# A change to a kernel

A Trainium2 kernel in Tile for eight cores. Each change is traced through the code before it is run; then its result is given, and at the end why.

## The kernel

This version passes the check below. Lines that stand in the diff are not repeated here, as marked.

~~~python
# ... lines 1 to 4 stand in the diff
BF = mybir.dt.bfloat16
F32 = mybir.dt.float32
U32 = mybir.dt.uint32
AF = mybir.ActivationFunctionType
OP = mybir.AluOpType
NC = 8
S = 64
HALF = 2.0 ** -0.5
EARLY = 16
# ... lines 14 to 28 stand in the diff
            ap = ins[key].rearrange(pat, **kw)
            t = pl.tile(list(ap.shape), BF, name=name)
            q.dma_start(out=t[:], in_=ap)
            setattr(self, name, t)
        self.rows = pl.tile([12, 128], BF, name="rows")
        self.crow = pl.tile([2, 256], BF, name="crow")
        self.brow = pl.tile([128, 1024], BF, name="brow")
# ... lines 36 to 61 stand in the diff
        w(nc.sync, "Wm", "L2_cond_weight_matrix", "(m p) n -> p m n", p=128)
        w(nc.sync, "Wx", "L3_cond_Wx", "(m p) n -> p m n", p=128)
        nc.sync.dma_start(out=Wh[:], in_=ins["L3_cond_Wh"].rearrange("(m p) n -> p m n", p=128))
    def load_x(self, xin, t0):
        for b in range(2):
            self.nc.sync.dma_start(out=xin[S * b:S * b + S, :], in_=self.ins["x"][b, bass.ds(t0, S), :])
    def consts(self):
        nc, pw = self.nc, self.pl
        self.ident = ident = pw.tile([128, 128], F32, name="ident")
        nc.gpsimd.memset(ident[:], 1.0)
        nc.gpsimd.affine_select(out=ident[:], in_=ident[:], pattern=[[-1, 128]], compare_op=OP.is_equal, fill=0.0, base=0, channel_multiplier=1)
        nc.vector.tensor_copy(self.ident_bf[:], ident[:])
        warm = pw.tile([1, 2], F32, name="warm")
        nc.vector.memset(warm[:], 0.0)
        nc.scalar.activation(warm[:], warm[:], AF.Sigmoid)
    def consts2(self):
        nc, pw, ident = self.nc, self.pl, self.ident
        self.mask = mask = pw.tile([128, 8], F32, name="mask")
        nc.gpsimd.memset(mask[:], 1.0)
        nc.gpsimd.affine_select(out=mask[:], in_=mask[:], pattern=[[-16, 8]], compare_op=OP.is_ge, fill=0.0, base=0, channel_multiplier=1)
        nc.gpsimd.affine_select(out=mask[:], in_=mask[:], pattern=[[16, 8]], compare_op=OP.is_ge, fill=0.0, base=15, channel_multiplier=-1)
        self.ones = pw.tile([128, 128], BF, name="ones")
        nc.vector.memset(self.ones[:], 1.0)
        self.bsel = bsel = pw.tile([2, 128], F32, name="bsel")
        nc.gpsimd.memset(bsel[:], 1.0)
        nc.gpsimd.affine_select(out=bsel[:], in_=bsel[:], pattern=[[1, 128]], compare_op=OP.is_ge, fill=0.0, base=0, channel_multiplier=-S)
        nc.gpsimd.affine_select(out=bsel[:], in_=bsel[:], pattern=[[-1, 128]], compare_op=OP.is_ge, fill=0.0, base=S - 1, channel_multiplier=S)
        self.iot = pw.tile([128, 2, 8], F32, name="iot")
        nc.gpsimd.iota(self.iot[:], pattern=[[0, 2], [1, 8]], base=0, channel_multiplier=0, allow_small_or_imprecise_dtypes=True)
        self.sel8 = pw.tile([8, 8, 128], BF, name="sel8")
        nc.vector.tensor_copy(self.sel8[:], ident[0:8, 0:8].unsqueeze(2).to_broadcast([8, 8, 128]))
    def columns(self):
        nc, pw, ib, condT = self.nc, self.pw, self.ident_bf, self.condT
        ct = self.ps([128, 64], BF)
        for m in range(2):
            nc.tensor.transpose(ct[:, 24 + 2 * m:26 + 2 * m], self.crow[:, 128 * m:128 * m + 128], ib[0:2, 0:2])
        nc.tensor.transpose(ct[:, 0:12], self.rows[:], ib[0:12, 0:12])
        nc.vector.tensor_copy(condT[:], ct[:, 24:28].rearrange("p (m b) -> p m b", m=2))
        self.cols = pw.tile([128, 12], F32, name="cols")
        nc.vector.tensor_copy(self.cols[:], ct[:, 0:12])
    def c(self, k, i, n=1):
        return self.cols[:, self.col[k] + i:self.col[k] + i + n]
    def keys(self):
        nc, pw, condT = self.nc, self.pw, self.condT
        self.Kd = pw.tile([128, 2, 2, 16], BF, name="Kd")
        self.Vd = pw.tile([128, 2, 2, 16], BF, name="Vd")
        nc.vector.memset(self.Kd[:], 0.0)
        nc.vector.memset(self.Vd[:], 0.0)
        kvp = self.ps([128, 4, 2])
        for j in range(4):
            for m in range(2):
                nc.tensor.matmul(kvp[:, j, :], lhsT=self.Wkv[:, m, 128 * j:128 * j + 128], rhs=condT[:, m, :], start=(m == 0), stop=(m == 1))
        kvd = pw.tile([128, 4, 2], F32, name="kvd")
        off = pw.tile([128, 4], F32, name="off")
        nc.vector.tensor_sub(off[:], self.c("L0_cond_b_kv", 0, 4), self.c("L0_cond_no_op_k", 0, 4))
        nc.vector.tensor_tensor(kvd[:], kvp[:], off[:].unsqueeze(2).to_broadcast([128, 4, 2]), OP.add)
        for m in range(2):
            nc.vector.tensor_tensor(self.Kd[:, :, m, 8 * m:8 * m + 8], self.mask[:].unsqueeze(1).to_broadcast([128, 2, 8]),
                                    kvd[:, m, :].unsqueeze(2).to_broadcast([128, 2, 8]), OP.mult)
        for m in range(2):
            nc.vector.tensor_tensor(self.Vd[:, :, m, 8 * m:8 * m + 8], self.mask[:].unsqueeze(1).to_broadcast([128, 2, 8]),
                                    kvd[:, 2 + m, :].unsqueeze(2).to_broadcast([128, 2, 8]), OP.mult)
        self.v0 = pw.tile([128, 2], BF, name="v0")
        nc.vector.tensor_copy(self.v0[:], self.c("L0_cond_no_op_v", 0, 2))
    def values(self):
        nc, pw = self.nc, self.pw
        Wpr = self.Wpr
        self.PV = pw.tile([16, 2, 256], BF, name="PV")
        pv = self.ps([16, 2, 256])
        for b in range(2):
            for m in range(2):
                nc.tensor.matmul(pv[:, b, :], lhsT=self.Vd[:, b, m, :], rhs=Wpr[:, m, :], start=(m == 0), stop=(m == 1))
        nc.vector.tensor_copy(self.PV[:], pv[:])
        oc = self.ps([128, 2])
        for j in range(2):
            for m in range(2):
                nc.tensor.matmul(oc[:, j:j + 1], lhsT=Wpr[:, m, 128 * j:128 * j + 128], rhs=self.v0[:, m:m + 1], start=(m == 0), stop=(m == 1))
        self.ocol = pw.tile([128, 2], F32, name="ocol")
        nc.vector.tensor_tensor(self.ocol[:], oc[:], self.c("L0_cond_b_proj", 0, 2), OP.add)
    def utter(self):
        nc, pw, pk, condT = self.nc, self.pw, self.pk, self.condT
        up = self.ps([128, 2, 2])
        for j in range(2):
            for m in range(2):
                nc.tensor.matmul(up[:, j, :], lhsT=self.Wp2[:, m, 128 * j:128 * j + 128], rhs=condT[:, m, :], start=(m == 0), stop=(m == 1))
        lt = self.ps([128, 2], BF)
        nc.tensor.transpose(lt[:], self.lrow[:], self.ident_bf[0:2, 0:2])
        lcol = pk.tile([128, 2], F32, name="lcol")
        nc.vector.tensor_copy(lcol[:], lt[:])
        u0 = pk.tile([128, 2, 2], F32, name="u0")
        nc.vector.tensor_tensor(u0[:], up[:], lcol[:].unsqueeze(2).to_broadcast([128, 2, 2]), OP.add)
        ue = pk.tile([128, 2, 2], F32, name="ue")
        nc.scalar.activation(ue[:], u0[:], AF.Erf, scale=HALF)
        self.uT = pw.tile([128, 2, 2], BF, name="uT")
        nc.vector.scalar_tensor_tensor(self.uT[:], ue[:], 1.0, u0[:], OP.add, OP.mult)
    def utter2(self):
        nc, pw = self.nc, self.pw
        cu = self.ps([2, 256])
        for m in range(2):
            nc.tensor.matmul(cu[:], lhsT=self.uT[:, m, :], rhs=self.Wm[:, m, :], start=(m == 0), stop=(m == 1))
        self.cu = pw.tile([2, 256], F32, name="cu")
        nc.vector.tensor_scalar(self.cu[:], cu[:], 0.5, None, OP.mult)
    def router_w(self):
        nc, pw = self.nc, self.pw
        rp = self.ps([128, 2, 16], BF)
        for m in range(2):
            nc.tensor.transpose(rp[:, m, 0:8], self.rtw[:, 128 * m:128 * m + 128], self.ident_bf[0:8, 0:8])
            nc.tensor.transpose(rp[:, m, 8:16], self.rttw[:, 128 * m:128 * m + 128], self.ident_bf[0:8, 0:8])
        self.rT = pw.tile([128, 2, 8], F32, name="rT")
        rtT = pw.tile([128, 2, 8], BF, name="rtT")
        nc.vector.tensor_copy(self.rT[:], rp[:, :, 0:8])
        nc.vector.tensor_copy(rtT[:], rp[:, :, 8:16])
        tp = self.ps([2, 8])
        for m in range(2):
            nc.tensor.matmul(tp[:], lhsT=self.condT[:, m, :], rhs=rtT[:, m, :], start=(m == 0), stop=(m == 1))
        self.tb = pw.tile([2, 8], F32, name="tb")
        nc.vector.tensor_copy(self.tb[:], tp[:])
    def transposed(self, dst, blocks, eng):
        nc = self.nc
        p = self.ps([128, len(blocks), 128], BF)
        for i, blk in enumerate(blocks):
            nc.tensor.transpose(p[:, i, :], blk, self.ident_bf[:])
        if eng is nc.scalar:
            nc.scalar.copy(dst, p[:])
        else:
            eng.tensor_copy(dst, p[:])
    def fill(self, n, rhs):
        w = rhs.shape[-1]
        for _ in range(n):
            self.nc.tensor.matmul(self.junk[:, 8:8 + w], lhsT=self.ident_bf[:], rhs=rhs, start=True, stop=True, skip_group_check=True)
    def up_w(self):
        nc, pw = self.nc, self.pw
        self.s1T = pw.tile([128, 8, 128], BF, name="s1T")
        self.s3T = pw.tile([128, 8, 128], BF, name="s3T")
        self.transposed(self.s1T[:], [self.sw1[:, a, 128 * m:128 * m + 128] for a in range(4) for m in range(2)], nc.scalar)
        self.transposed(self.s3T[:], [self.sw3[:, a, 128 * m:128 * m + 128] for a in range(4) for m in range(2)], nc.vector)
    def up_w2(self):
        nc, pw = self.nc, self.pw
        self.r1T = pw.tile([128, 16, 128], BF, name="r1T")
        for i in range(2):
            self.transposed(self.r1T[:, 8 * i:8 * i + 8], [self.rw1[:, e, 128 * m:128 * m + 128] for e in range(4 * i, 4 * i + 4) for m in range(2)],
                            nc.vector if i else nc.scalar)
    def down_s(self):
        nc, pw = self.nc, self.pw
        self.s2T = pw.tile([128, 4, 256], BF, name="s2T")
        self.transposed(self.s2T[:].rearrange("p a (m d) -> p (a m) d", m=2), [self.sw2[:, m, 128 * a:128 * a + 128] for a in range(4) for m in range(2)], nc.scalar)
        self.r2T = pw.tile([128, 8, 256], BF, name="r2T")
    def down_r(self, i):
        self.transposed(self.r2T[:, 4 * i:4 * i + 4, :].rearrange("h e (a d) -> h (e a) d", a=2),
                        [self.rw2[:, e, a, :] for e in range(4 * i, 4 * i + 4) for a in range(2)], self.nc.vector if i else self.nc.scalar)
    def run(self, xin, xz, x3t, first, xzs):
        nc, pk, ib = self.nc, self.pk, self.ident_bf
        def prep(f, *a):
            if first:
                f(*a)
        prep(self.columns)
        xp = self.ps([128, 2, 128], BF)
        for m in range(2):
            nc.tensor.transpose(xp[:, m, :], xin[:, 128 * m:128 * m + 128], ib[:])
        xTb = pk.tile([128, 2, 128], BF, name="xTb")
        nc.vector.tensor_copy(xTb[:], xp[:])
        prep(self.keys)
        q = self.ps([128, 2, 128])
        for j in range(2):
# ... lines 226 to 242 stand in the diff
                nc.tensor.matmul(a[:, j, S * b:S * b + S], lhsT=self.PV[:, b, 128 * j:128 * j + 128], rhs=w1[:, S * b:S * b + S], start=True, stop=True)
        x1 = pk.tile([128, 2, 128], F32, name="x1")
        x1b = pk.tile([128, 2, 128], BF, name="x1b")
        for j in range(2):
            nc.vector.scalar_tensor_tensor(x1[:, j, :], a[:, j, :], self.ocol[:, j:j + 1], xTb[:, j, :], OP.add, OP.add)
        nc.scalar.copy(x1b[:], x1[:])
        lg = self.ps([128, 8])
# ... lines 250 to 256 stand in the diff
        nc.vector.tensor_add(se[:], s[:], self.rb[:])
        mx = pk.tile([128, 8], F32, name="mx")
        ix = pk.tile([128, 8], U32, name="ix")
        nc.vector.max(mx[:], se[:])
        nc.vector.max_index(ix[:], mx[:], se[:])
        ixf = pk.tile([128, 2], F32, name="ixf")
        nc.vector.tensor_copy(ixf[:], ix[:, 0:2])
        oh = pk.tile([128, 2, 8], F32, name="oh")
        nc.vector.tensor_tensor(oh[:], self.iot[:], ixf[:].unsqueeze(2).to_broadcast([128, 2, 8]), OP.is_equal)
        tk = pk.tile([128, 8], F32, name="tk")
        nc.vector.tensor_add(tk[:], oh[:, 0, :], oh[:, 1, :])
        ssel = pk.tile([128, 8], F32, name="ssel")
        den = pk.tile([128, 4], F32, name="den")
        nc.vector.tensor_mul(ssel[:], s[:], tk[:])
        nc.vector.reduce_sum(den[:, 0:1], ssel[:], mybir.AxisListType.X)
        nc.vector.tensor_scalar(den[:, 1:2], den[:, 0:1], 1e-9, None, OP.add)
        nc.vector.tensor_scalar(den[:, 3:4], den[:, 0:1], 1e-9, None, OP.is_gt)
        nc.vector.reciprocal(den[:, 2:3], den[:, 1:2])
        g1 = pk.tile([128, 8], F32, name="g1")
        g0 = pk.tile([128, 8], F32, name="g0")
        nc.vector.tensor_scalar(g0[:], tk[:], 0.5, None, OP.mult)
# ... lines 278 to 283 stand in the diff
                for m in range(2):
                    nc.tensor.matmul(u[:, e, :], lhsT=getattr(self, w)[:, 2 * e + m, :], rhs=x1b[:, m, :], start=(m == 0), stop=(m == 1))
        sg = pk.tile([128, 4, 128], F32, name="sg")
        nc.scalar.activation(sg[:], u1[:], AF.Sigmoid)
        t1 = pk.tile([128, 4, 128], F32, name="t1")
# ... lines 289 to 295 stand in the diff
            for e in range(4):
                for m in range(2):
                    nc.tensor.matmul(r[:, e, :], lhsT=self.r1T[:, 8 * i + 2 * e + m, :], rhs=x1b[:, m, :], start=(m == 0), stop=(m == 1))
            er = pk.tile([128, 4, 128], F32, name=f"er{i}")
            nc.scalar.activation(er[:], r[:], AF.Erf, scale=HALF)
            g = pk.tile([128, 4, 128], F32, name=f"g{i}")
            nc.vector.scalar_tensor_tensor(g[:], er[:], 1.0, r[:], OP.add, OP.mult)
            gs.append(g)
        cp = self.ps([8, 128])
# ... lines 305 to 312 stand in the diff
            for e in range(4):
                nc.tensor.matmul(cb[:, e, :], lhsT=self.sel8[:, 4 * i + e, :], rhs=combT[:], start=True, stop=True)
            nc.vector.tensor_mul(hr[:, 4 * i:4 * i + 4, :], gs[i][:], cb[:])
        for i in range(2):
            prep(self.down_r, i)
        for j in range(2):
            for e in range(4):
# ... lines 320 to 335 stand in the diff
                j = 2 * gates[i // 2] + i % 2
                nc.tensor.matmul(z[:, i, :], lhsT=self.brow[:, 128 * j:128 * j + 128], rhs=self.ones[:], start=(i == 0), stop=False, skip_group_check=True)
        for m in range(2):
            for j in range(2):
                nc.tensor.matmul(y2[:, j, :], lhsT=self.Wm[:, 2 + m, 128 * j:128 * j + 128], rhs=x2b[:, m, :], start=False, stop=(m == 1), skip_group_check=True)
        prep(self.fill, 3, x2b[:].rearrange("p m n -> p (m n)"))
        x3 = pk.tile([128, 2, 128], F32, name="x3")
        x3b = pk.tile([128, 2, 128], BF, name="x3b")
        nc.vector.tensor_tensor(x3b[:], y2[:], x2[:], OP.add)
        nc.vector.tensor_tensor(x3[:], y2[:], x2[:], OP.add)
        for z, gates in zip(zs, halves):
            for i in range(4):
                j = 2 * gates[i // 2] + i % 2
                for m in range(2):
                    nc.tensor.matmul(z[:, i, :], lhsT=self.Wx[:, m, 128 * j:128 * j + 128], rhs=x3b[:, m, :], start=False, stop=(m == 1), skip_group_check=True)
        for n, d in [(EARLY, xzs), (S, xz)]:
            if d is None:
                continue
            dst = d.rearrange("p (t k b) -> p k b t", k=8, b=2)
# ... lines 355 to 364 stand in the diff
    out = outs[0]
    pid = nc.partition_id()
    with tc.sbuf_pool(name="sb", bufs=1) as sb, tc.psum_pool(name="pz", bufs=1) as pz:
        zg = pz.tile([128, 512], F32, name="zg")
        Wh = sb.tile([128, 2, 1024], BF, name="Wh")
        ident_bf = sb.tile([128, 128], BF, name="ident_bf")
        condT = sb.tile([128, 2, 2], BF, name="condT")
        xza = sb.tile([128, S * 16], BF, name="xza")
        xzs = sb.tile([128, EARLY * 16], BF, name="xzs")
        Cs = sb.tile([128, 4], F32, name="Cs")
        x3a = sb.tile([128, 256], F32, name="x3a")
        xzb = sb.tile([128, 2 * S * 16], BF, name="xzb")
        x3b = sb.tile([128, 2 * 256], F32, name="x3b")
        exza = sb.tile([128, NC, S * 16], BF, name="exza")
        ex3a = sb.tile([128, NC, 256], F32, name="ex3a")
# ... lines 380 to 410 stand in the diff
        n = 0
        for d, m in pairs:
            n += cc.remote_dma_broadcast_einops(d[:], m[:], remote_sem=recv, repeat="R p f -> S p R f")
        cc.wait_inc(recv, n, acquire=[d[:] for d, _ in pairs])
def lstm_tiles(sb):
    G = 2 * NC
    hist = sb.tile([128, 2, G, 2, S], BF, name="hist")
# ... lines 418 to 424 stand in the diff
    FL = 480
    G = 2 * NC
    def gate_in(g):
        if g < NC:
            return xza[:] if g == 0 else exza[:, g, :]
        c, q = divmod(g - NC, 2)
        return exzb[:, NC // 2 + c, S * 16 * q:S * 16 * (q + 1)]
    def resid(g):
        if g < NC:
            return x3a[:] if g == 0 else ex3a[:, g, :]
# ... lines 435 to 524 stand in the diff
~~~

## The check

Each version is built for the chip and then run in the instruction-level simulator with its race detector on. The run must end, and the outputs must be finite and agree with the reference within bounds. A version can fail by a data race, a semaphore race, a deadlock, NaN or inf, wrong values, a read of memory that it has not written, or a refusal by the build. The simulator fills memory that was never written with NaN and refuses most reads of bytes that still belong to an earlier tile. Tile gives a tile its slot at its first write; tiles of one tag take their slots in the order in which the code first writes them, while other ready work may be reordered; a deadlock over slots is found when the kernel is built.

## Change 1, to the kernel above

~~~diff
--- before.py
+++ after.py
@@ -1,4 +1,3 @@
-import copy
 import concourse.bass as bass
 import concourse.tile as tile
 from concourse import mybir
@@ -14,15 +13,22 @@
 def input_shard_spec():
     return {}
 class Front:
-    def __init__(self, tc, ins, pl, condT, ident_bf):
-        self.tc, self.nc, self.ins, self.pl = tc, tc.nc, ins, pl
+    def __init__(self, tc, ins, pl, condT, ident_bf, banks):
+        self.tc, self.nc, self.ins, self.pl, self.pw, self.pk = tc, tc.nc, ins, pl, pl, pl
         self.condT, self.ident_bf = condT, ident_bf
-    def on(self, pw, pk, pp, py):
-        o = copy.copy(self)
-        o.pw, o.pk, o.pp, o.py = pw, pk, pp, py
-        return o
-    def ps(self, shape, dt=F32):
-        return self.pp.tile(shape, dt, name="ps")
+        self.banks, self.turn = banks, 0
+    def ps(self, shape, dt=F32, bank=None):
+        if bank is None:
+            bank = self.turn % 6
+            self.turn += 1
+        n = 1
+        for d in shape[1:]:
+            n *= d
+        t = self.banks[bank]
+        t = t[0:shape[0], 0:n] if dt == F32 else t[0:shape[0], 0:(n + 1) // 2].bitcast(dt)
+        if len(shape) == 2:
+            return t
+        return t.rearrange("p (a b) -> p a b", b=shape[2])
     def load(self, Wh, xin, t0):
         nc, ins, pl = self.nc, self.ins, self.pl
         def w(q, name, key, pat, **kw):
@@ -36,26 +42,27 @@
         self.rb = pl.tile([128, 8], BF, name="rb")
         nc.scalar.dma_start(out=self.crow[:], in_=ins["cond_1024"][:, :])
         self.load_x(xin, t0)
-        w(nc.scalar, "Wkv", "L0_cond_W_kv", "(m p) n -> p m n", p=128)
         r0 = 0
         self.col = {}
-        for k, n in [("L0_cond_b_kv", 4), ("L0_cond_no_op_k", 2), ("L0_cond_no_op_v", 2), ("L0_cond_b_q", 2), ("L0_cond_b_proj", 2)]:
+        for k, n, q in [("L0_cond_b_kv", 4, nc.scalar), ("L0_cond_no_op_k", 2, nc.scalar), ("L0_cond_no_op_v", 2, nc.gpsimd),
+                        ("L0_cond_b_q", 2, nc.gpsimd), ("L0_cond_b_proj", 2, nc.gpsimd)]:
             ap = ins[k].rearrange("(m p) -> m p", p=128) if "_b_" in k else ins[k].rearrange("a (m h) b d -> (a m b) (h d)", m=2)
-            nc.scalar.dma_start(out=self.rows[r0:r0 + n, :], in_=ap)
+            q.dma_start(out=self.rows[r0:r0 + n, :], in_=ap)
             self.col[k] = r0
             r0 += n
+        w(nc.scalar, "Wkv", "L0_cond_W_kv", "(m p) n -> p m n", p=128)
         w(nc.sync, "Wq", "L0_cond_W_q", "(m p) n -> p m n", p=128)
-        w(nc.sync, "sw1", "L1_cond_sw1", "(a p) d -> p a d", p=128)
         w(nc.sync, "Wpr", "L0_cond_W_proj", "(m p) n -> p m n", p=128)
         w(nc.gpsimd, "rtw", "L1_cond_router_w", "e d -> e d")
         w(nc.gpsimd, "rttw", "L1_cond_router_t_w", "e d -> e d")
-        w(nc.gpsimd, "lrow", "L2_cond_b_proj", "(m p) -> m p", p=128)
+        w(nc.sync, "sw1", "L1_cond_sw1", "(a p) d -> p a d", p=128)
         w(nc.sync, "sw3", "L1_cond_sw3", "(a p) d -> p a d", p=128)
         w(nc.sync, "rw1", "L1_cond_rw1", "e p d -> p e d")
-        w(nc.sync, "sw2", "L1_cond_sw2", "(a p) h -> p a h", p=128)
         nc.gpsimd.dma_start(out=self.rb[:], in_=ins["L1_cond_router_bias"].rearrange("(o e) -> o e", o=1).to_broadcast([128, 8]))
+        w(nc.gpsimd, "lrow", "L2_cond_b_proj", "(m p) -> m p", p=128)
         nc.vector.memset(self.brow[:], 0.0)
         nc.gpsimd.dma_start(out=self.brow[0:1, :], in_=ins["L3_cond_b"].rearrange("(o e) -> o e", o=1))
+        w(nc.sync, "sw2", "L1_cond_sw2", "(a p) h -> p a h", p=128)
         self.rw2 = pl.tile([128, 8, 2, 128], BF, name="rw2")
         nc.sync.dma_start(out=self.rw2[:], in_=ins["L1_cond_rw2"].rearrange("e (a p) h -> p e a h", p=128))
         w(nc.sync, "Wp2", "L2_cond_W_proj", "(m p) n -> p m n", p=128)
@@ -226,17 +233,17 @@
             for m in range(2):
                 nc.tensor.matmul(q[:, j, :], lhsT=self.Wq[:, m, 128 * j:128 * j + 128], rhs=xTb[:, m, :], start=(m == 0), stop=(m == 1))
         qT = pk.tile([128, 2, 128], BF, name="qT")
-        for j in range(2):
-            nc.scalar.activation(qT[:, j, :], q[:, j, :], AF.Identity, bias=self.c("L0_cond_b_q", j))
-        prep(self.values)
+        nc.scalar.activation(qT[:, 0, :], q[:, 0, :], AF.Identity, bias=self.c("L0_cond_b_q", 0))
+        nc.vector.tensor_scalar(qT[:, 1, :], q[:, 1, :], self.c("L0_cond_b_q", 1), None, OP.add)
         sc = self.ps([16, 128])
         for b in range(2):
             for m in range(2):
                 nc.tensor.matmul(sc[:, S * b:S * b + S], lhsT=self.Kd[:, b, m, :], rhs=qT[:, m, S * b:S * b + S], start=(m == 0), stop=(m == 1))
         w1 = pk.tile([16, 128], BF, name="w1")
         nc.scalar.activation(w1[:], sc[:], AF.Sigmoid)
+        prep(self.values)
         prep(self.router_w)
-        prep(self.utter)
+        prep(self.up_w)
         a = self.ps([128, 2, 128])
         for j in range(2):
             for b in range(2):
@@ -250,7 +257,6 @@
         nc.tensor.matmul(lg[:], lhsT=self.bsel[:], rhs=self.tb[:], start=True, stop=False)
         for m in range(2):
             nc.tensor.matmul(lg[:], lhsT=x1[:, m, :], rhs=self.rT[:, m, :], start=False, stop=(m == 1))
-        prep(self.up_w)
         s = pk.tile([128, 8], F32, name="s")
         nc.scalar.activation(s[:], lg[:], AF.Sigmoid)
         se = pk.tile([128, 8], F32, name="se")
@@ -278,6 +284,7 @@
         nc.vector.scalar_tensor_tensor(g1[:], ssel[:], den[:, 2:3], g0[:], OP.mult, OP.subtract)
         comb = pk.tile([128, 8], F32, name="comb")
         nc.vector.scalar_tensor_tensor(comb[:], g1[:], den[:, 3:4], g0[:], OP.mult, OP.add)
+        prep(self.up_w2)
         u1, u3 = self.ps([128, 4, 128]), self.ps([128, 4, 128])
         for u, w in ((u1, "s1T"), (u3, "s3T")):
             for e in range(4):
@@ -289,7 +296,7 @@
         nc.vector.tensor_mul(t1[:], sg[:], u1[:])
         hs = pk.tile([128, 4, 128], BF, name="hs")
         nc.vector.tensor_mul(hs[:], t1[:], u3[:])
-        prep(self.up_w2)
+        prep(self.down_s)
         gs = []
         for i in range(2):
             r = self.ps([128, 4, 128])
@@ -305,8 +312,7 @@
         nc.tensor.transpose(cp[:], comb[:], self.ident[:])
         combT = pk.tile([8, 128], BF, name="combT")
         nc.vector.tensor_scalar(combT[:], cp[:], 0.5, None, OP.mult)
-        prep(self.down_s)
-        y = self.py.tile([128, 2, 128], F32, name="y")
+        y = self.ps([128, 2, 128], bank=6)
         hr = pk.tile([128, 8, 128], BF, name="hr")
         for i in range(2):
             cb = self.ps([128, 4, 128])
@@ -320,16 +326,17 @@
                 nc.tensor.matmul(y[:, j, :], lhsT=self.s2T[:, e, 128 * j:128 * j + 128], rhs=hs[:, e, :], start=(e == 0), stop=False)
             for e in range(8):
                 nc.tensor.matmul(y[:, j, :], lhsT=self.r2T[:, e, 128 * j:128 * j + 128], rhs=hr[:, e, :], start=False, stop=(e == 7))
+        prep(self.utter)
         prep(self.utter2)
         prep(self.fill, 2, hr[:].rearrange("p m n -> p (m n)")[:, 0:480])
         x2 = pk.tile([128, 2, 128], F32, name="x2")
         x2b = pk.tile([128, 2, 128], BF, name="x2b")
         nc.vector.scalar_tensor_tensor(x2b[:], y[:], 1.0 / 3.0, x1[:], OP.mult, OP.add)
         nc.vector.scalar_tensor_tensor(x2[:], y[:], 1.0 / 3.0, x1[:], OP.mult, OP.add)
-        y2 = self.ps([128, 2, 128])
+        y2 = self.ps([128, 2, 128], bank=3)
         for j in range(2):
             nc.tensor.matmul(y2[:, j, :], lhsT=self.cu[:, 128 * j:128 * j + 128], rhs=self.bsel[:], start=(j == 0), stop=False, skip_group_check=True)
-        zs = [self.ps([128, 4, 128]) for _ in range(2)]
+        zs = [self.ps([128, 4, 128], bank=k) for k in (4, 6)]
         halves = [(1, 0), (3, 2)]
         for z, gates in zip(zs, halves):
             for i in range(8 // 2):
@@ -355,10 +362,10 @@
             src = [z[:].rearrange("p k (b t) -> p k b t", b=2)[:, :, :, 0:n] for z in zs]
             nc.scalar.copy(dst[:, 0:4], src[0])
             nc.vector.tensor_copy(dst[:, 4:8], src[1])
-        yt = self.ps([128, 256])
+        yt = self.ps([128, 256], bank=5)
         for j in range(2):
             nc.tensor.transpose(yt[:, 128 * j:128 * j + 128], x3[:, j, :], self.ident[:])
-        nc.vector.tensor_copy(x3t, yt[:])
+        nc.scalar.copy(x3t, yt[:])
         prep(self.fill, 3, x3b[:].rearrange("p m n -> p (m n)"))
 def kernel(tc: tile.TileContext, ins: dict, outs: list) -> None:
     nc = tc.nc
@@ -380,31 +387,31 @@
         exzb = sb.tile([128, NC, 2 * S * 16], BF, name="exzb")
         ex3b = sb.tile([128, NC, 512], F32, name="ex3b")
         lt = lstm_tiles(sb)
-        with tc.sbuf_pool(name="pl", bufs=1) as pl:
-            fr = Front(tc, ins, pl, condT, ident_bf)
-            fr.junk = zg
-            nc.vector.memset(zg[:, 0:8], 0.0)
-            nc.vector.memset(Cs[:], 0.0)
-            xin = pl.tile([128, 256], BF, name="xin")
-            fr.consts()
-            fr.load(Wh, xin, pid * S)
-            fr.consts2()
-            nc.gpsimd.memset(xzb[:], 0.0)
-            nc.gpsimd.memset(x3b[:], 0.0)
-            with tc.If(pid > 3):
-                with tc.sbuf_pool(name="pv", bufs=1) as pw, tc.sbuf_pool(name="pj", bufs=1) as pk, \
-                        tc.psum_pool(name="pq", bufs=6) as pp, tc.psum_pool(name="pr", bufs=1) as py:
-                    fb = fr.on(pw, pk, pp, py)
-                    for q in range(2):
-                        xi = pk.tile([128, 256], BF, name="xi")
-                        fb.load_x(xi, pid * (2 * S) + q * S)
-                        fb.run(xi, xzb[:, S * 16 * q:S * 16 * (q + 1)], x3b[:, 256 * q:256 * q + 256], q == 0, None)
-            with tc.sbuf_pool(name="pw", bufs=1) as pw, tc.sbuf_pool(name="pk", bufs=1) as pk, \
-                    tc.psum_pool(name="pp", bufs=6) as pp, tc.psum_pool(name="py", bufs=1) as py:
-                fr.on(pw, pk, pp, py).run(xin, xza[:], x3a[:], True, xzs[:])
+        banks = [pz.tile([128, 512], F32, name=f"bank{i}") for i in range(7)]
+        fr = Front(tc, ins, sb, condT, ident_bf, banks)
+        fr.junk = zg
+        nc.vector.memset(zg[:, 0:8], 0.0)
+        nc.vector.memset(Cs[:], 0.0)
+        xin = sb.tile([128, 256], BF, name="xin")
+        fr.consts()
+        fr.load(Wh, xin, pid * S)
+        fr.consts2()
+        nc.gpsimd.memset(xzb[:], 0.0)
+        nc.gpsimd.memset(x3b[:], 0.0)
+        fr.run(xin, xza[:], x3a[:], True, xzs[:])
+        with tc.If(pid > 3):
+            with tc.sbuf_pool(name="pk", bufs=1) as pk:
+                fr.pk = pk
+                for q in range(2):
+                    xi = pk.tile([128, 256], BF, name="xi")
+                    fr.load_x(xi, pid * (2 * S) + q * S)
+                    fr.run(xi, xzb[:, S * 16 * q:S * 16 * (q + 1)], x3b[:, 256 * q:256 * q + 256], False, None)
+        idle = sb.tile([128, 8, 256], F32, name="idle")
+        for _ in range(5):
+            nc.gpsimd.tensor_copy(idle[:], x3a[:].unsqueeze(1).to_broadcast([128, 8, 256]))
         gather(tc, [(exza, xza), (ex3a, x3a), (exzb, xzb), (ex3b, x3b)])
         with tc.If(pid == 0, preferred_fallthrough_block=True):
-            lstm(tc, out, lt, Wh, ident_bf, condT, zg, Cs, xzs, xza, x3a, exza, ex3a, exzb, ex3b)
+            lstm(tc, out, lt, banks, Wh, ident_bf, condT, zg, Cs, xzs, xza, x3a, exza, ex3a, exzb, ex3b)
 def gather(tc, pairs):
     with tc.collective(replica_groups=[list(range(NC))], shared_outs=[d[:] for d, _ in pairs], sems=1) as cc:
         (recv,) = cc.sems
@@ -418,7 +425,7 @@
     Is = [sb.tile([128, 8], F32, name=f"ia{i}") for i in range(2)]
     Os = [sb.tile([128, 4], F32, name=f"os{i}") for i in range(2)]
     return hist, Is, Os, [sb.tile([128, 256], BF, name=f"ot{g}") for g in range(G)]
-def lstm(tc, out, lt, Wh, ident_bf, condT, zg, Cs, xzs, xza, x3a, exza, ex3a, exzb, ex3b):
+def lstm(tc, out, lt, banks, Wh, ident_bf, condT, zg, Cs, xzs, xza, x3a, exza, ex3a, exzb, ex3b):
     nc = tc.nc
     gate_cols = [256, 0, 768, 512]
     GE = "sem-ge"
@@ -435,90 +442,83 @@
         c, q = divmod(g - NC, 2)
         return ex3b[:, NC // 2 + c, 256 * q:256 * q + 256]
     hist, Is, Os, ots = lt
-    with tc.psum_pool(name="lp", bufs=1) as lp:
-        P = [lp.tile([128, 512], F32, name=f"p{g}") for g in range(4)]
-        Cp = lp.tile([128, 8], F32, name="Cp")
-        FT = lp.tile([128, 8], F32, name="FT")
-        op = lp.tile([128, 512], F32, name="op")
-        for si, (T0, T1) in enumerate([(0, (G - 1) * S), ((G - 1) * S, G * S)]):
-            sP, sA, sD, sX, sY, sO, sQ = [tc.alloc_semaphore(f"{n}{si}") for n in "PADXYOQ"]
-            dn = {}
-            n = T1 - T0
-            nq = 0
-            with tc.tile_critical(done=dn):
-                def xz_mm(t):
-                    r, tt = divmod(T0 + t, S)
-                    zsrc = xzs[:] if T0 + t < EARLY else gate_in(r)
-                    for g in range(4):
-                        o = 16 * tt + 4 * g
-                        mm = nc.tensor.matmul(P[g][:, 0:4], lhsT=ident_bf[:], rhs=zsrc[:, o:o + 4], start=True, stop=False, skip_group_check=True)
-                        if t:
-                            mm.wait_op(sA, 3 * (t - 1) + 2, GE)
-                def fill(w, wait=None):
-                    mm = nc.tensor.matmul(op[:, 0:w], lhsT=ident_bf[:], rhs=Wh[:, 0, 0:w], start=True, stop=True, skip_group_check=True)
-                    if wait:
-                        mm.wait_op(sQ, wait, GE)
-                xz_mm(0)
+    P, (Cp, FT, op) = banks[0:4], banks[4:7]
+    for si, (T0, T1) in enumerate([(0, (G - 1) * S), ((G - 1) * S, G * S)]):
+        sP, sA, sD, sX, sY, sO, sQ = [tc.alloc_semaphore(f"{n}{si}") for n in "PADXYOQ"]
+        dn = {}
+        n = T1 - T0
+        nq = 0
+        with tc.tile_critical(done=dn):
+            def xz_mm(t):
+                r, tt = divmod(T0 + t, S)
+                zsrc = xzs[:] if T0 + t < EARLY else gate_in(r)
+                for g in range(4):
+                    o = 16 * tt + 4 * g
+                    mm = nc.tensor.matmul(P[g][:, 0:4], lhsT=ident_bf[:], rhs=zsrc[:, o:o + 4], start=True, stop=False, skip_group_check=True)
+                    if t:
+                        mm.wait_op(sA, 3 * (t - 1) + 2, GE)
+            def fill(w, wait=None):
+                mm = nc.tensor.matmul(op[:, 0:w], lhsT=ident_bf[:], rhs=Wh[:, 0, 0:w], start=True, stop=True, skip_group_check=True)
+                if wait:
+                    mm.wait_op(sQ, wait, GE)
+            xz_mm(0)
+            fresh = False
+            for t in range(n):
+                T = T0 + t
+                r, tt = divmod(T, S)
+                h = condT if T == 0 else hist[:, :, (T - 1) // S, :, (T - 1) % S]
+                for g in range(4):
+                    for m in range(2):
+                        for k in range(2):
+                            c0 = gate_cols[g] + 128 * k
+                            mm = nc.tensor.matmul(P[g][:, 2 * k:2 * k + 2], lhsT=Wh[:, m, c0:c0 + 128], rhs=h[:, m, :], start=False, stop=(m == 1), skip_group_check=True)
+                            if t and g == 0 and m == 0 and k == 0:
+                                mm.wait_op(sD, 2 * t, GE)
+                    mm.then_inc(sP, 1)
+                ob = r and tt == S // 2
+                fill(FL, nq if fresh else None)
                 fresh = False
-                for t in range(n):
-                    T = T0 + t
-                    r, tt = divmod(T, S)
-                    h = condT if T == 0 else hist[:, :, (T - 1) // S, :, (T - 1) % S]
-                    for g in range(4):
-                        for m in range(2):
-                            for k in range(2):
-                                c0 = gate_cols[g] + 128 * k
-                                mm = nc.tensor.matmul(P[g][:, 2 * k:2 * k + 2], lhsT=Wh[:, m, c0:c0 + 128], rhs=h[:, m, :], start=False, stop=(m == 1), skip_group_check=True)
-                                if t and g == 0 and m == 0 and k == 0:
-                                    mm.wait_op(sD, 2 * t, GE)
-                        mm.then_inc(sP, 1)
-                    ob = r and tt == S // 2
-                    fill(FL, nq if fresh else None)
-                    fresh = False
+                fill(FL)
+                if not ob:
                     fill(FL)
-                    if not ob:
-                        fill(FL)
-                        if T < 3:
-                            fill(512)
-                            fill(512)
-                    else:
-                        opb = op[:, 0:128].bitcast(BF)
-                        for m in range(2):
-                            tr = nc.tensor.transpose(opb[:, 128 * m:128 * m + 128], hist[:, m, r - 1].rearrange("p b t -> p (b t)"), ident_bf[:])
-                        tr.then_inc(sO, 1)
-                    if t + 1 < n:
-                        xz_mm(t + 1)
-                    ia, os = Is[t % 2], Os[t % 2]
-                    nc.scalar.activation(FT[:, 0:4], P[0][:, 0:4], AF.Sigmoid).wait_op(sP, 4 * t + 1, GE).then_inc(sY, 1)
-                    nc.scalar.activation(ia[:, 0:8:2], P[1][:, 0:4], AF.Sigmoid).wait_op(sP, 4 * t + 2, GE).then_inc(sA, 1)
-                    nc.scalar.activation(zg[:, 1:8:2], P[2][:, 0:4], AF.Tanh).wait_op(sP, 4 * t + 3, GE).then_inc(sX, 1)
-                    nc.scalar.activation(os[:], P[3][:, 0:4], AF.Sigmoid).wait_op(sP, 4 * t + 4, GE).then_inc(sA, 1)
-                    nc.scalar.activation(FT[:, 4:8], Cp[:, 1:8:2], AF.Tanh).wait_op(sD, 2 * t + 1, GE).then_inc(sA, 1)
-                    nc.vector.tensor_mul(ia[:, 1:8:2], FT[:, 0:4], Cs[:]).wait_op(sY, 2 * t + 1, GE).then_inc(sX, 1)
-                    nc.vector.tensor_tensor_scan(Cp[:], zg[:, 0:8], ia[:], 0.0, OP.mult, OP.add).wait_op(sX, 2 * t + 2, GE).then_inc(sD, 1)
-                    nc.vector.tensor_mul(hist[:, :, r, :, tt], os[:].rearrange("p (m b) -> p m b", m=2), FT[:, 4:8].rearrange("p (m b) -> p m b", m=2)).wait_op(sA, 3 * t + 3, GE).then_inc(sD, 1)
-                    nc.vector.tensor_copy(Cs[:], Cp[:, 1:8:2]).wait_op(sD, 2 * t + 1, GE).then_inc(sY, 1)
-                    if ob:
-                        nq += 1
-                        fresh = True
-                        nc.vector.tensor_tensor(ots[r - 1][:], resid(r - 1), opb, OP.add).wait_op(sO, nq, GE).then_inc(sQ, 1)
-                early = T0 == 0
-                rr = range(0, G - 2) if early else [G - 2]
-                dn[(sP, 4 * n)] = [ident_bf[:], Wh[:], exzb[:]] + ([condT[:], xzs[:], xza[:], exza[:]] if early else [])
-                dn[(sA, 3 * n)] = [p[:] for p in P]
-                dn[(sD, 2 * n)] = [hist[:], FT[:], zg[:], Is[0][:], Is[1][:], Os[0][:], Os[1][:]]
-                dn[(sY, 2 * n)] = [Cs[:], Cp[:]]
-                dn[(sX, 2 * n)] = []
-                dn[(sO, nq)] = []
-                dn[(sQ, nq)] = [op[:], ex3b[:]] + ([x3a[:], ex3a[:]] if early else []) + [ots[g][:] for g in rr]
-            for g in rr:
-                store(nc, out, ots[g], g)
-        g = G - 1
-        pt = P[0][:, 0:128].bitcast(BF)
-        for m in range(2):
-            nc.tensor.transpose(pt[:, 128 * m:128 * m + 128], hist[:, m, g].rearrange("p b t -> p (b t)"), ident_bf[:])
-        nc.vector.tensor_tensor(ots[g][:], resid(g), pt, OP.add)
-        store(nc, out, ots[g], g)
+                else:
+                    opb = op[:, 0:128].bitcast(BF)
+                    for m in range(2):
+                        tr = nc.tensor.transpose(opb[:, 128 * m:128 * m + 128], hist[:, m, r - 1].rearrange("p b t -> p (b t)"), ident_bf[:])
+                    tr.then_inc(sO, 1)
+                if t + 1 < n:
+                    xz_mm(t + 1)
+                ia, os = Is[t % 2], Os[t % 2]
+                nc.scalar.activation(FT[:, 0:4], P[0][:, 0:4], AF.Sigmoid).wait_op(sP, 4 * t + 1, GE).then_inc(sY, 1)
+                nc.scalar.activation(ia[:, 0:8:2], P[1][:, 0:4], AF.Sigmoid).wait_op(sP, 4 * t + 2, GE).then_inc(sA, 1)
+                nc.scalar.activation(zg[:, 1:8:2], P[2][:, 0:4], AF.Tanh).wait_op(sP, 4 * t + 3, GE).then_inc(sX, 1)
+                nc.scalar.activation(os[:], P[3][:, 0:4], AF.Sigmoid).wait_op(sP, 4 * t + 4, GE).then_inc(sA, 1)
+                nc.scalar.activation(FT[:, 4:8], Cp[:, 1:8:2], AF.Tanh).wait_op(sD, 2 * t + 1, GE).then_inc(sA, 1)
+                nc.vector.tensor_mul(ia[:, 1:8:2], FT[:, 0:4], Cs[:]).wait_op(sY, 2 * t + 1, GE).then_inc(sX, 1)
+                nc.vector.tensor_tensor_scan(Cp[:, 0:8], zg[:, 0:8], ia[:], 0.0, OP.mult, OP.add).wait_op(sX, 2 * t + 2, GE).then_inc(sD, 1)
+                nc.vector.tensor_mul(hist[:, :, r, :, tt], os[:].rearrange("p (m b) -> p m b", m=2), FT[:, 4:8].rearrange("p (m b) -> p m b", m=2)).wait_op(sA, 3 * t + 3, GE).then_inc(sD, 1)
+                nc.vector.tensor_copy(Cs[:], Cp[:, 1:8:2]).wait_op(sD, 2 * t + 1, GE).then_inc(sY, 1)
+                if ob:
+                    nq += 1
+                    fresh = True
+                    nc.vector.tensor_tensor(ots[r - 1][:], resid(r - 1), opb, OP.add).wait_op(sO, nq, GE).then_inc(sQ, 1)
+            early = T0 == 0
+            rr = range(0, G - 2) if early else [G - 2]
+            dn[(sP, 4 * n)] = [ident_bf[:], Wh[:], exzb[:]] + ([condT[:], xzs[:], xza[:], exza[:]] if early else [])
+            dn[(sA, 3 * n)] = [p[:] for p in P]
+            dn[(sD, 2 * n)] = [hist[:], FT[:], zg[:], Is[0][:], Is[1][:], Os[0][:], Os[1][:]]
+            dn[(sY, 2 * n)] = [Cs[:], Cp[:]]
+            dn[(sX, 2 * n)] = []
+            dn[(sO, nq)] = []
+            dn[(sQ, nq)] = [op[:], ex3b[:]] + ([x3a[:], ex3a[:]] if early else []) + [ots[g][:] for g in rr]
+        for g in rr:
+            store(nc, out, ots[g], g)
+    g = G - 1
+    pt = P[0][:, 0:128].bitcast(BF)
+    for m in range(2):
+        nc.tensor.transpose(pt[:, 128 * m:128 * m + 128], hist[:, m, g].rearrange("p b t -> p (b t)"), ident_bf[:])
+    nc.vector.tensor_tensor(ots[g][:], resid(g), pt, OP.add)
+    store(nc, out, ots[g], g)
 def store(nc, out, ot, g):
     for b in range(2):
         nc.sync.dma_start(out=out[b, S * g:S * g + S, :], in_=ot[S * b:S * b + S, :])
~~~

### Trace

1. Hunks in order.
- The `copy` import and `on` go. `ps` now returns a view of `banks[turn % 6]` or of a named bank.
- `load` reorders DMAs. Three `rows` loads move to `nc.gpsimd`.
- `qT[:, 1, :]` moves to VectorE. `values`, `up_w`, `up_w2`, `down_s` and `utter` move.
- `y` takes bank 6, `y2` bank 3, `zs` banks 4 and 6, `yt` bank 5. The `x3t` copy moves to ScalarE.
- `kernel` allocates seven `[128, 512]` F32 banks in `pz` and puts all front tiles in `sb`. The main `run` precedes the `If`, whose runs get `first=False`. Five GpSimd copies write `idle`.
- `lstm` uses `banks[0:4]` as `P` and `banks[4:7]` as `Cp, FT, op`. The `T < 3` fills go, and the scan writes `Cp[:, 0:8]`.

2. Space. PSUM holds `zg` plus seven banks, 8 × 2 KiB, exactly the eight banks. In SBUF, the exchange tiles take 16384 + 8192 + 32768 + 16384 bytes, `hist` 8192, `ots` 8192 and `idle` 8192. Weights and prepared copies add about 45 KiB, and each set of run tiles about 21 KiB. The total is near 190 KiB of roughly 208, more than 5 KiB under.

3. Views. The largest BF request is `r1T`'s `[128, 8, 128]`: n = 1024, `0:512` F32 columns, one bank. `lt` `[128, 2]` BF takes one F32 column, bitcast to two elements, an aligned pair.

4. Does a rotating bank get reassigned while its view is live? Main run, turn to bank:
- 0 `ct`→0, 1 `xp`→1, 2 `kvp`→2, 3 `q`→3, 4 `sc`→4, 5 `pv`→5
- 6 `oc`→0, 7 `rp`→1, 8 `tp`→2, 9 and 10 `up_w`→3, 4, 11 `a`→5
- 12 `lg`→0, 13 and 14 `up_w2`→1, 2, 15 `u1`→3, 16 `u3`→4, 17 `down_s`→5
- 18 and 19 `r`→0, 1, 20 `cp`→2, 21 and 22 `cb`→3, 4, 23 `down_r`→5
- 24 `down_r`→0, 25 `up`→1, 26 `lt`→2, 27 `cu`→3

The views live together are `u1`/`u3` (3, 4) and `up`/`lt` (1, 2), which are distinct. `hs` reads `u3` before `cb` returns to bank 4. `pv` is copied to `PV` before `a` writes bank 5. Every other view is read before the next `ps` call that reaches its bank. These accesses lie outside `tile_critical`, so Tile tracks them on the bank tile.

5. Fixed banks. `cu` in bank 3 is read by `tensor_scalar(self.cu[:], cu[:], 0.5, ...)` before `y2` writes bank 3. `zs[1]` writes bank 6 after `x2b` and `x2` have read `y`. `y2`, both `zs` and `yt` sit in 3, 4, 6 and 5, with no rotating call between them.

6. The runs inside the `If` make 11 rotating calls each, starting at turn 28.
- First: `xp`→4, `q`→5, `sc`→0, `a`→1, `lg`→2, `u1`→3, `u3`→4, `r`→5, 0, `cp`→1, `cb`→2, 3.
- That list has 12 entries, so step 6's count is corrected to 12, and the second run starts at turn 40, bank 4 again, with the same map.
- The last `cb` (3) is read into `hr` before `y2` writes bank 3. `xp` writes bank 4 after the previous run's `nc.scalar.copy(dst[:, 0:4], src[0])`.

7. Written bits. The Trainium skill, PSUM — Partial Sum Buffer, states that a starting matmul clears the bits over its whole bank on the quadrants written, and a later matmul overwrites where a bit is clear. `y2` with `start=(j == 0)` clears bank 3 on all 128 partitions, so j = 1 overwrites columns 128:256, and the `Wm` matmuls add. Each `z` starts at `i == 0` in its own bank. `y` finishes j = 0 before j = 1 starts, and no matmul between touches bank 6. Stale contents never enter a sum.

8. Moved preparation: does each name exist before its read?
- `PV` and `ocol` come from `values`, now ahead of `a`.
- `s1T`/`s3T` come from `up_w` before `u1`; `r1T` precedes the `r` loop.
- `down_s` creates `s2T` and `r2T` before `down_r` and `y`.
- `uT` is written directly before `utter2`.
- With `first=False`, `cols`, `Kd`, `PV`, `ocol`, `tb`, `rT`, the transposed weights and `self.cu` are read from `sb`, written by the unconditional main run on every core. None depends on `x`.

9. Tag clash in `sb`, `bufs=1`? `run` allocates `name="x3b"` of `[128, 2, 128]` BF from `pk`, which for the main run is now `sb`, through `pl, pl, pl`. `kernel` already holds `sb.tile([128, 2 * 256], F32, name="x3b")`. Tiles of one tag share the pool's slots, here one. The kernel's tile is first written by `nc.gpsimd.memset(x3b[:], 0.0)`, before `fr.run`, and takes the slot. It is released only after all its accessors, among them the `If` copy and `gather(... (ex3b, x3b))`.

10. The run's tile is first written by `tensor_tensor(x3b[:], y2[:], x2[:], OP.add)` and waits for that slot. The `z` matmuls read it, `xza` is copied from `z`, and `gather` sends `xza` in the same collective that reads the kernel's `x3b`. The slot waits on the collective, and the collective waits on a tile needing the slot. Previously `pk` was a separate pool, which kept the two names apart. This rests on `name` supplying the tag when none is given; the printed code relies on that already, since the old `name="ps"` with `bufs=6` rotated its tiles. The cycle exists on every schedule.

11. Other names in `sb`: `ident`, `s`, `g0`/`g1` and the `lstm_tiles` names. `g = pk.tile(..., name=f"g{i}")` repeats `"g0"` and `"g1"`, but those earlier tiles are last read by `comb`, before the loop, so they release. No other front name matches a kernel tile.

12. New operands. The `qT` add reads PSUM on VectorE with an F32 pointer scalar from `cols`, next to a ScalarE read of bank 3, which Tile serializes within the tile. The GpSimd `rows` loads write disjoint partitions. `idle` is written from `x3a` in SBUF, after `nc.scalar.copy(x3t, yt[:])`.

13. `lstm`. `P`, `Cp`, `FT` and `op` remain separate banks, and all waits are unchanged. The removed fills were called without `wait` and carried no increment. `dn` now names whole banks `Cp[:]` and `FT[:]`, only as completion entries. `xz_mm` starts each `P[g]` afresh.

14. Weighing. Banks, written bits, moved preparation and the recurrence close on printed lines. The one fault is the shared `x3b` tag in a one-slot pool, a slot cycle met while the kernel is built, before any simulated access. The forecast is a deadlock found at build.

Verdict before the run: it deadlocks (chance of passing: 14 in 100).

### Result

The version deadlocked.

~~~text
concourse.bass_interp.DeadlockException: Deadlock detected!
Tile x3b_520 (needed by I-521, InstTensorTensor from kernel.py::351) is waiting for a slot of tag 'x3b' (without tag= or offset=, a tile's tag is its name) of pool 'sb' (bufs=1); all of that tag's slots are held by x3b_116.
If the tiles on a line above must be live at the same time, raise bufs= for their tag or give some of them another tag.
Core 0, ins I-522, InstTensorTensor from kernel.py::352 deadlocked waiting for instruction I-521, InstTensorTensor from kernel.py::351 to start in instruction I-522
Core 0, ins I-523, InstMatmult from kernel.py::357 deadlocked waiting for instruction I-521, InstTensorTensor from kernel.py::351 to complete in instruction I-523
Core 0, ins I-524, InstMatmult from kernel.py::357 deadlocked waiting for instruction I-521, InstTensorTensor from kernel.py::351 to complete in instruction I-524
Core 0, ins I-524, InstMatmult from kernel.py::357 deadlocked waiting for instruction I-523, InstMatmult from kernel.py::357 to start in instruction I-524
Core 0, ins I-525, InstMatmult from kernel.py::357 deadlocked waiting for instruction I-524, InstMatmult from kernel.py::357 to start in instruction I-525
Core 0, ins I-527, InstMatmult from kernel.py::357 deadlocked waiting for instruction I-521, InstTensorTensor fro
~~~

## Trying a fix

Steps 9 and 10 found this. `x3b_116` is the kernel's F32 tile, `x3b_520` the run's BF tile that `I-521` writes first, and tag `x3b` of pool `sb` has one slot. Both must live, so the run's tile needs its own tag.

~~~diff
--- before.py
+++ after.py
@@ -348,5 +348,5 @@
         prep(self.fill, 3, x2b[:].rearrange("p m n -> p (m n)"))
         x3 = pk.tile([128, 2, 128], F32, name="x3")
-        x3b = pk.tile([128, 2, 128], BF, name="x3b")
+        x3b = pk.tile([128, 2, 128], BF, name="x3bf")
         nc.vector.tensor_tensor(x3b[:], y2[:], x2[:], OP.add)
         nc.vector.tensor_tensor(x3[:], y2[:], x2[:], OP.add)
~~~

The new tag repeats no printed name, so `I-521` no longer waits on the kernel's tile. `g0` and `g1` still repeat, but release after `comb`. The cost is 512 bytes per partition in `sb`; a recount with both run sets gives about 203 KiB of roughly 208, tighter than step 2's total. Tiles on left-out lines or a fault hidden by the deadlock are the remaining risks, so a pass is likely but not certain. Chance of passing: 77 in 100.

The patched version passed the check.

The run confirms that a separate tag removes the cycle, that the space suffices, and that no hidden fault fails this check; the patched version was not run on a chip. The patch cures the fault, adds no order and gives up no part of the change. The run does not confirm the forecast's 203 KiB or prove each hunk alone. The printed code shows no other place that needs mending.

## Why change 1 failed

The deciding rule is in the message: without `tag=` or `offset=`, a tile's tag is its name, and tiles of one tag share the pool's slots, here one. Before the change both names stood as well, but `pk` was a pool apart from `sb`, so each tile had a slot of its own.

On a chip. The build stops while the instructions are being ordered, so no program exists and nothing reaches a chip.

The trace in hindsight. The verdict was right, and steps 9 and 10 decided it. The message settles the assumption in step 10 that `name` supplies the tag. Step 6 said "11 rotating calls each"; the count is 12, as the step itself corrected, and turn 40 does give bank 4. Step 1's "all front tiles in `sb`" is too wide: the runs inside the `If` take their run tiles from the pool `pk`. Step 2's "near 190 KiB" is too low: the items it lists come to about 183 KiB, and `Wh`, `xza`, `xzs`, `x3a`, `xzb`, `x3b` and the small kernel tiles add about 14 KiB, before the weights and run sets are counted more closely. The total rests partly on weight shapes that are not printed; the pass shows that the space suffices, not a figure. The trace named no second fault. The patched version keeps the bank map, the moved preparation and the `lstm` edits, so steps 3 to 8, 12 and 13 agree with its simulator pass.

To carry over. When a change hands an existing pool to code that used to allocate from its own pool, list the tags on both sides, where a tile without `tag=` or `offset=` has its name as its tag. For each tag that both sides use, count the tiles that must be live together against `bufs`. With `bufs=1`, check that no access of the first tile depends, directly or through other work, on the second tile's first write.
